# A change to a kernel

A Trainium2 kernel in Tile for eight cores. Each change is traced through the code before it is run; then its result is given, and at the end why.

## The reference

~~~python
import numpy as np
import jax
import jax.numpy as jnp
def _softmax(x, axis=-1):
    return jax.nn.softmax(x, axis=axis)
def _gelu(x):
    return jax.nn.gelu(x, approximate=True)
def _silu(x):
    return jax.nn.silu(x)
def _sigmoid(x):
    return jax.nn.sigmoid(x)
def _layernorm(x, axis=-1, eps=1e-05):
    m = jnp.mean(x, axis=axis, keepdims=True)
    v = jnp.var(x, axis=axis, keepdims=True)
    return (x - m) / jnp.sqrt(v + eps)
def _scatter_add(tgt, idx, src, axis=0):
    return tgt.at[idx].add(src)
def _segment_sum(src, seg, n):
    return jax.ops.segment_sum(src, seg, n)
kernel_name = 'mk_adj_preln_d1_adj_r2_0e4020'
def setup_float32(seed: int=0):
    np.random.seed(seed)
    _w = jnp.asarray
    def _rec_inputs():
        import jax
        import jax.numpy as jnp
        _gk = jax.random.key(0)
        x = -0.000929 + 1 * jax.random.normal(jax.random.fold_in(_gk, 1), (8192, 128), jnp.float32)
        _a = jax.random.bernoulli(jax.random.fold_in(_gk, 2), 0.000976562, (8192, 8192))
        _a = jnp.logical_or(_a, jnp.swapaxes(_a, -1, -2))
        _a = jnp.logical_or(_a, jnp.eye(8192, dtype=bool))
        _af = _a.astype(jnp.float32)
        adj = _af
        return (x, adj)
    x, adj = _rec_inputs()
    def _L0_gnn_setup():
        import jax, jax.numpy as jnp
        import numpy as np
        ALPHA = 0.2
        NEG_INF = -9000000000000000.0
        LN_EPS = 1e-05
        N = 2048
        IN_F = 128
        OUT_F = 128
        HEADS = 4
        HEAD_DIM = OUT_F // HEADS
        EDGE_PROB = 0.02
        key = jax.random.key(0)
        kx, ka, kw, kav = jax.random.split(key, 4)
        x = jax.random.normal(kx, (N, IN_F), dtype=jnp.float32)
        adj = jax.random.bernoulli(ka, EDGE_PROB, (N, N)).astype(jnp.float32)
        adj = jnp.maximum(adj, jnp.eye(N, dtype=jnp.float32))
        def xavier(k, shape, gain=1.414):
            fan_in, fan_out = (shape[0], shape[1])
            bound = gain * np.sqrt(6.0 / (fan_in + fan_out))
            return jax.random.uniform(k, shape, jnp.float32, -bound, bound)
        W = xavier(kw, (IN_F, OUT_F))
        a = xavier(kav, (2 * HEAD_DIM, 1))
        gamma = jnp.ones((OUT_F,), dtype=jnp.float32)
        beta = jnp.zeros((OUT_F,), dtype=jnp.float32)
        return {'x': x, 'adj': adj, 'W': W, 'a': a, 'gamma': gamma, 'beta': beta}
    _L0_gnn_all = _L0_gnn_setup()
    _L0_gnn_in = {k: v for k, v in _L0_gnn_all.items() if k in ('W', 'a', 'gamma', 'beta')}
    del _L0_gnn_all
    return {'x': x, 'adj': adj, 'L0_gnn_W': _L0_gnn_in['W'], 'L0_gnn_a': _L0_gnn_in['a'], 'L0_gnn_gamma': _L0_gnn_in['gamma'], 'L0_gnn_beta': _L0_gnn_in['beta']}
def reference_float32(x, adj, L0_gnn_W, L0_gnn_a, L0_gnn_gamma, L0_gnn_beta):
    import jax
    import jax.numpy as jnp
    def _L0_gnn_ref(x, adj, W, a, gamma, beta):
        import jax, jax.numpy as jnp
        import numpy as np
        ALPHA = 0.2
        NEG_INF = -9000000000000000.0
        LN_EPS = 1e-05
        N = 2048
        IN_F = 128
        OUT_F = 128
        HEADS = 4
        HEAD_DIM = OUT_F // HEADS
        EDGE_PROB = 0.02
        n = x.shape[0]
        head_dim = a.shape[0] // 2
        heads = W.shape[1] // head_dim
        h = (x @ W).reshape(n, heads, head_dim)
        src = jnp.einsum('nhd,d->nh', h, a[:head_dim, 0])
        dst = jnp.einsum('nhd,d->nh', h, a[head_dim:, 0])
        e = src[:, :, None] + dst.T[None, :, :]
        e = jnp.where(e > 0, e, ALPHA * e)
        mask = adj[:, None, :] > 0
        e = jnp.where(mask, e, NEG_INF)
        attn = jax.nn.softmax(e, axis=-1)
        out = jnp.einsum('nhm,mhd->nhd', attn, h)
        out = out.reshape(n, heads * head_dim)
        mu = jnp.mean(out, axis=-1, keepdims=True)
        var = jnp.var(out, axis=-1, keepdims=True)
        out = (out - mu) / jnp.sqrt(var + LN_EPS) * gamma + beta
        return out
    h = jnp.maximum(_layernorm(x, axis=-1), 0.0)
    x = x + _L0_gnn_ref(h, adj, L0_gnn_W, L0_gnn_a, L0_gnn_gamma, L0_gnn_beta)
    return x
_drawn_inputs = setup_float32
def setup_float32(seed=0):
    import zlib
    import numpy as np
    out = dict(_drawn_inputs(seed))
    spreads = {'L0_gnn_gamma': (1.0, 0.2), 'L0_gnn_beta': (0.0, 0.1)}
    factors = {}
    for name, (base, spread) in spreads.items():
        noise = np.random.default_rng([zlib.crc32(name.encode()), seed]).standard_normal(out[name].shape)
        drawn = base * np.exp(spread * noise) if base else spread * noise
        out[name] = jnp.asarray(drawn.astype(out[name].dtype))
    for name, factor in factors.items():
        out[name] = (out[name] * factor).astype(out[name].dtype)
    return out
def setup_inputs():
    return {k: jnp.asarray(v).astype(jnp.bfloat16) for k, v in setup_float32(0).items()}
def reference(**inputs):
    out = reference_float32(**{k: v.astype(jnp.float32) for k, v in inputs.items()})
    return jax.tree.map(lambda v: v.astype(jnp.bfloat16), out)
~~~

## The kernel

This version passes the check below.

~~~python
from concourse import mybir
import concourse.bass as bass
BF = mybir.dt.bfloat16
F32 = mybir.dt.float32
I32 = mybir.dt.int32
ACT = mybir.ActivationFunctionType
ALU = mybir.AluOpType
AX = mybir.AxisListType
P = 128
H = 4
D = 32
T = 8
R = 8
NB = R * T
FW = 33
GW = H * FW
GC = GW + H
EPS = 1e-5
NG = 4
NGRP = NB // NG
ORDER = [2 * r for r in range(R)] + [2 * r + 1 for r in range(R)]
B_IN_GROUP = {g: (0 if n == 0 else 1 if n % 3 == 2 else 2) for n, g in enumerate(ORDER)}
HEADS = [3, 2, 0, 1]
POS = [(s % 2) * 4 + s // 2 for s in range(T)]
def input_shard_spec():
    return {
        "adj": (("core_a", "core_b", "hbm"), None),
        "x": (("core_a", "core_b", "hbm"), None),
    }
def rsqrt(nc, pool, out, var, shape, tag):
    ve = pool.tile(shape, F32, name="ve" + tag)
    nc.vector.tensor_scalar(out=ve[:], in0=var, scalar1=EPS, scalar2=None, op0=ALU.add)
    ib = pool.tile(shape, I32, name="ib" + tag)
    nc.vector.tensor_scalar(
        out=ib[:], in0=ve[:].bitcast(I32), scalar1=1, scalar2=None, op0=ALU.logical_shift_right
    )
    nc.vector.tensor_scalar(
        out=out.bitcast(I32), in0=ib[:], scalar1=-1.0, scalar2=float(0x5F3759DF),
        op0=ALU.mult, op1=ALU.add,
    )
    nc.vector.tensor_scalar(out=ve[:], in0=ve[:], scalar1=-0.5, scalar2=None, op0=ALU.mult)
    t = pool.tile(shape, F32, name="nt" + tag)
    for _ in range(2):
        nc.vector.tensor_tensor(out=t[:], in0=out, in1=out, op=ALU.mult)
        nc.vector.tensor_tensor(out=t[:], in0=t[:], in1=ve[:], op=ALU.mult)
        nc.vector.scalar_tensor_tensor(
            out=out, in0=t[:], scalar=1.5, in1=out, op0=ALU.add, op1=ALU.mult
        )
def kernel(tc, ins, outs):
    nc = tc.nc
    adj, x = ins["adj"], ins["x"]
    W, a = ins["L0_gnn_W"], ins["L0_gnn_a"]
    gamma, beta = ins["L0_gnn_gamma"], ins["L0_gnn_beta"]
    out = outs[0]
    with (
        tc.sbuf_pool(name="const", bufs=1) as cp,
        tc.sbuf_pool(name="atp", bufs=6) as atp,
        tc.sbuf_pool(name="anp", bufs=3) as anp,
        tc.sbuf_pool(name="xp", bufs=2) as xpool,
        tc.sbuf_pool(name="pp", bufs=4) as ppool,
        tc.sbuf_pool(name="xgp", bufs=4) as xgpool,
        tc.sbuf_pool(name="pgp", bufs=4) as pgpool,
        tc.sbuf_pool(name="bp", bufs=4) as bpool,
    ):
        xj = cp.tile([P, T, P], BF, name="xj")
        nc.sync.dma_start(out=xj[:], in_=x[:, :].rearrange("(t p) f -> p t f", p=P))
        a_bc = cp.tile([P, 2, D], BF, name="a_bc")
        nc.scalar.dma_start(
            out=a_bc[:].rearrange("p s d -> p (s d)"),
            in_=a[:, :].rearrange("k o -> (o k)").partition_broadcast(P),
        )
        w_ext = cp.tile([P, 136], BF, name="w_ext")
        nc.sync.dma_start(out=w_ext[:, 0:128], in_=W[:, :])
        ebig = cp.tile([P, 3 * P], BF, name="ebig")
        nc.gpsimd.memset(ebig[:], 1.0)
        nc.gpsimd.affine_select(
            out=ebig[:], in_=ebig[:], compare_op=ALU.is_equal, fill=0.0,
            base=P, pattern=[[-1, 3 * P]], channel_multiplier=1,
        )
        ident = ebig[:, P : 2 * P]
        ones = cp.tile([P, P], BF, name="ones")
        nc.vector.memset(ones[:], 1.0)
        groups = {}
        def load_group(g):
            at = atp.tile([P, NG, T * P], BF, name="at")
            for u in range(2):
                nc.sync.dma_start_transpose(
                    out=at[:, :, u * 512 : (u + 1) * 512],
                    in_=adj[:, g * NG * P : (g + 1) * NG * P].rearrange("(m u) c -> u m c", u=2)[u],
                )
            groups.setdefault(g, [None, None])[0] = at
        def load_natural(g):
            nb = B_IN_GROUP[g]
            if nb == 0:
                groups[g][1] = False
                return
            an = anp.tile([P, T, nb * P], BF, name=f"an{nb}")
            c0 = (g + 1) * NG * P - nb * P
            for u in range(2):
                nc.sync.dma_start(
                    out=an[:].rearrange("p (b u) c -> u p b c", u=2)[u],
                    in_=adj[:, c0 : c0 + nb * P].rearrange("(b p u) c -> u p b c", p=P, u=2)[u],
                )
            groups[g][1] = an
        load_group(ORDER[0])
        xT = cp.tile([P, T * P], BF, name="xT")
        zT = cp.tile([P, T * P], BF, name="zT")
        stats = cp.tile([P, T, 6], F32, name="stats")
        mv = cp.tile([P, T, 2], F32, name="mv")
        rstd = cp.tile([P, T], F32, name="rstd")
        G_own = cp.tile([P, T, GC], BF, name="G_own")
        R_bc = cp.tile([P, H, T * P], BF, name="R_bc")
        rdiag = cp.tile([P, T, H, P], BF, name="rdiag")
        G = cp.tile([P, 2, R, T // 2, GC], BF, name="G")
        qall = cp.tile([P, 2, R, T // 2, H], F32, name="qall")
        neg1 = cp.tile([P, 1], F32, name="neg1")
        nc.vector.memset(neg1[:], -1.0)
        def warm(ps, n):
            for _ in range(n):
                nc.tensor.matmul(
                    ps[:].rearrange("p a b -> p (a b)")[:, 0:384], lhsT=ones[:], rhs=ebig[:],
                    start=True, stop=True, skip_group_check=True,
                )
        with tc.psum_pool(name="ps0", bufs=1) as ps0:
            px = ps0.tile([P, T * P], BF, name="px")
            pc = ps0.tile([P, T * P], F32, name="pc")
            pf = ps0.tile([P, T, 256], F32, name="pf")
            ph = ps0.tile([P, T, H], F32, name="ph")
            with tc.manual_schedule(engines={mybir.EngineType.DVE, mybir.EngineType.Activation, mybir.EngineType.PE}):
                center = cp.tile([P, P], BF, name="center")
                nc.vector.tensor_scalar(
                    out=center[:], in0=ident, scalar1=1.0, scalar2=-1.0 / P, op0=ALU.mult, op1=ALU.add
                )
                warm(pf, 6)
                for t in range(T):
                    nc.tensor.transpose(px[:, t * P : (t + 1) * P], xj[:, t, :], ident)
                for t in range(T):
                    nc.vector.bn_stats(out=stats[:, t, :], in_=xj[:, t, :])
                for t in range(T):
                    nc.vector.bn_aggr(out=mv[:, t, :], in_=stats[:, t, :])
                wa = cp.tile([P, 2, H, D], F32, name="wa")
                for s, half in ((0, 1), (1, 0)):
                    nc.vector.tensor_tensor(
                        out=wa[:, s],
                        in0=w_ext[:, 0:128].rearrange("p (h d) -> p h d", h=H),
                        in1=a_bc[:, half : half + 1, :].to_broadcast([P, H, D]),
                        op=ALU.mult,
                    )
                with nc.allow_low_precision("projection of W on a, used as a bf16 matmul operand"):
                    nc.vector.tensor_reduce(
                        out=w_ext[:, 128:136],
                        in_=wa[:].rearrange("p s h d -> p (s h) d"),
                        op=ALU.add,
                        axis=AX.X,
                    )
                for c in range(2):
                    cs = slice(c * 512, (c + 1) * 512)
                    nc.scalar.activation(out=xT[:, cs], in_=px[:, cs], func=ACT.Copy)
                    nc.tensor.matmul(pc[:, cs], lhsT=center[:], rhs=xT[:, cs], start=True, stop=True)
                for c in range(2):
                    cs = slice(c * 512, (c + 1) * 512)
                    nc.scalar.activation(out=zT[:, cs], in_=pc[:, cs], func=ACT.Relu)
                    for t in range(4 * c, 4 * c + 4):
                        nc.tensor.matmul(
                            pf[:, t, 0:136], lhsT=zT[:, t * P : (t + 1) * P], rhs=w_ext[:],
                            start=True, stop=True, skip_group_check=True,
                        )
                rsqrt(nc, cp, rstd[:], mv[:, :, 1], [P, T], "0")
                e = cp.tile([P, T, 8], F32, name="e")
                v = cp.tile([P, T, H], F32, name="v")
                vr = cp.tile([P, T, H], F32, name="vr")
                r_own = cp.tile([P, T, H], BF, name="r_own")
                nc.vector.tensor_tensor(
                    out=e[:], in0=pf[:, :, 128:136], in1=rstd[:].unsqueeze(2).to_broadcast([P, T, 8]), op=ALU.mult
                )
                nc.scalar.activation(out=v[:], in_=e[:, :, 0:4], func=ACT.Exp, scale=0.2)
                nc.scalar.activation(out=G_own[:, :, GW : GW + H], in_=e[:, :, 0:4], func=ACT.Exp, scale=0.8)
                nc.scalar.activation(out=r_own[:], in_=e[:, :, 4:8], func=ACT.Exp, scale=0.8)
                nc.vector.tensor_tensor(
                    out=vr[:], in0=v[:], in1=rstd[:].unsqueeze(2).to_broadcast([P, T, H]), op=ALU.mult
                )
                nc.vector.tensor_copy(
                    G_own[:, :, 0:GW].rearrange("p t (h k) -> p t h k", k=FW)[:, :, :, D : D + 1],
                    v[:].unsqueeze(3),
                )
                for c in range(2):
                    ts = slice(4 * c, 4 * c + 4)
                    nc.vector.tensor_tensor(
                        out=G_own[:, ts, 0:GW].rearrange("p t (h k) -> p t h k", k=FW)[:, :, :, 0:D],
                        in0=pf[:, ts, 0:128].rearrange("p t (h d) -> p t h d", d=D),
                        in1=vr[:, ts, :].unsqueeze(3).to_broadcast([P, 4, H, D]),
                        op=ALU.mult,
                    )
                rv = r_own[:].rearrange("p (b w) h -> p w b h", w=2)
                for u in range(2):
                    phv = ph[:].rearrange("p (b u) h -> p u b h", u=2)[:, u]
                    for w in range(2):
                        c0 = P * (1 - w) + u
                        nc.tensor.matmul(
                            phv, lhsT=ebig[:, c0 : c0 + 2 * P - 1 : 2], rhs=rv[:, w],
                            start=(u == 0 and w == 0), stop=(u == 1 and w == 1), skip_group_check=True,
                        )
                r_nat = cp.tile([P, T, H], BF, name="r_nat")
                nc.scalar.activation(out=r_nat[:], in_=ph[:], func=ACT.Copy)
                for h in HEADS:
                    eng = nc.gpsimd if h == HEADS[1] else nc.vector
                    eng.tensor_tensor(
                        out=rdiag[:, :, h, :],
                        in0=ident.unsqueeze(1).to_broadcast([P, T, P]),
                        in1=r_nat[:, :, h : h + 1].to_broadcast([P, T, P]),
                        op=ALU.mult,
                    )
        psA_cm = tc.psum_pool(name="psA", bufs=1)
        psA = psA_cm.__enter__()
        psY_cm = tc.psum_pool(name="psY", bufs=2)
        psY = psY_cm.__enter__()
        acc = psA.tile([P, T, 256], F32, name="acc")
        with tc.manual_schedule(engines={mybir.EngineType.Activation, mybir.EngineType.PE}):
            warm(acc, 3)
            for h in HEADS:
                pr = psY.tile([P, T * P], F32, name="y")
                for c in range(2):
                    nc.tensor.matmul(
                        pr[:, c * 512 : (c + 1) * 512], lhsT=ones[:],
                        rhs=rdiag[:].rearrange("p (b u) h c -> p u b h c", u=2)[:, c, :, h, :],
                        start=True, stop=True,
                    )
                nc.scalar.activation(out=R_bc[:, h, :], in_=pr[:], func=ACT.Copy)
                warm(acc, 1)
            warm(acc, 3)
        for g in ORDER[1:3]:
            groups[g] = [None, None]
            load_natural(g)
        with tc.collective(replica_groups=[list(range(R))], shared_outs=[G[:, 0], G[:, 1]], sems=2) as cc:
            for c in range(2):
                cc.remote_dma_broadcast_einops(
                    G[:, c].rearrange("p r t f -> p r (t f)"),
                    G_own[:, 4 * c : 4 * c + 4].rearrange("p t f -> p (t f)"),
                    remote_sem=cc.sems[c], repeat="R p f -> S p R f",
                )
            for c in range(2):
                cc.wait_inc(cc.sems[c], 16, acquire=[G[:, c]])
        nc.vector.tensor_copy(qall[:, 0], G[:, 0, :, :, GW:GC])
        def gcols(jb):
            r_, t_ = jb // T, jb % T
            return G[:, t_ // 4, r_, t_ % 4, :]
        def qcol(jb, n):
            r_, t_ = jb // T, jb % T
            return qall[:, t_ // 4, r_, t_ % 4, n : n + 1]
        a_jobs, b_jobs = [], []
        for g in ORDER:
            nb = B_IN_GROUP[g]
            for k in range(NG - nb):
                a_jobs.append((g, k))
            for k in range(nb):
                b_jobs.append((g, NG - nb + k, k))
        started = set()
        def first_of(s):
            bank = s // 2
            if bank in started:
                return False
            started.add(bank)
            return True
        def p_matmuls(p_ap, jb, h, pos, rhs):
            for s in range(T):
                nc.tensor.matmul(
                    acc[:, s, h * FW : (h + 1) * FW],
                    lhsT=p_ap[:, pos[s] * P : (pos[s] + 1) * P],
                    rhs=rhs[:, h * FW : (h + 1) * FW],
                    start=first_of(s), stop=False, skip_group_check=True,
                )
        def need(g, ahead, which):
            n = min(ORDER.index(g) + ahead, NGRP - 1)
            for x_ in ORDER[: n + 1]:
                if x_ not in groups:
                    groups[x_] = [None, None]
                if groups[x_][which] is None:
                    (load_group, load_natural)[which](x_)
        gb = cp.tile([P, 2, P], BF, name="gb")
        xi = cp.tile([P, T // 2, 2, P], BF, name="xi")
        def late_loads():
            nc.sync.dma_start(out=gb[:, 0, :], in_=gamma[:].partition_broadcast(P))
            nc.sync.dma_start(out=gb[:, 1, :], in_=beta[:].partition_broadcast(P))
            nc.sync.dma_start(out=xi[:], in_=x[:, :].rearrange("(b p u) f -> p b u f", p=P, u=2))
            nc.vector.tensor_copy(qall[:, 1], G[:, 1, :, :, GW:GC])
        events = []
        seq = 0
        def ev(t_, fn, *args):
            nonlocal seq
            events.append((t_, seq, fn, args))
            seq += 1
        live = {}
        def ts_max(dst, jb, h):
            nc.vector.tensor_scalar(
                out=dst, in0=R_bc[:, h, :], scalar1=qcol(jb, h), scalar2=1.0, op0=ALU.mult, op1=ALU.max,
            )
        def x_start(i, pn):
            g, k = a_jobs[i]
            need(g, 2, 0)
            for h in range(H - pn, H):
                xg = xgpool.tile([P, T * P], BF, name="xg")
                ts_max(xg[:], g * NG + k, h)
                live[("x", i, h)] = xg
        def a_start(i, pn):
            g, k = a_jobs[i]
            xm = xpool.tile([P, 3, T * P], BF, name="xm")
            for h in range(H - pn):
                ts_max(xm[:, h, :], g * NG + k, h)
            live[("xm", i)] = xm
        def a_mul(i, nd):
            g, k = a_jobs[i]
            xm = live.pop(("xm", i))
            pm = ppool.tile([P, 3, T * P], BF, name="pm")
            nc.vector.tensor_tensor(
                out=pm[:, 0:nd], in0=xm[:, 0:nd],
                in1=groups[g][0][:, k : k + 1, :].to_broadcast([P, nd, T * P]), op=ALU.mult,
            )
            live[("a", i)] = pm
        def g_start(i, h):
            g, k = a_jobs[i]
            pg = pgpool.tile([P, T * P], BF, name="pg")
            nc.gpsimd.tensor_tensor(out=pg[:], in0=live.pop(("x", i, h))[:], in1=groups[g][0][:, k, :], op=ALU.mult)
            live[("g", i, h)] = pg
        def a_end(i, h):
            g, k = a_jobs[i]
            jb = g * NG + k
            p_matmuls(live[("a", i)][:, h, :], jb, h, POS, gcols(jb))
        def g_end(i, h):
            g, k = a_jobs[i]
            p_matmuls(live.pop(("g", i, h))[:], g * NG + k, h, POS, gcols(g * NG + k))
        IDENT = list(range(T))
        def y_start(i, h, first):
            g, k, kb = b_jobs[i]
            jb = g * NG + k
            if first:
                need(g, 1, 1)
            an = groups[g][1]
            y = psY.tile([P, T * P], F32, name="y")
            for s in range(T):
                nc.tensor.matmul(
                    y[:, s * P : (s + 1) * P], lhsT=an[:, s, kb * P : (kb + 1) * P],
                    rhs=rdiag[:, s, h, :], start=s % 4 == 0, stop=s % 4 == 3, skip_group_check=True,
                )
            pb = bpool.tile([P, T * P], BF, name="pb")
            nc.scalar.activation(out=pb[:], in_=y[:], func=ACT.Relu, bias=neg1[:], scale=qcol(jb, h))
            live[("b", i, h)] = pb
        def b_end(i, h):
            g, k, kb = b_jobs[i]
            jb = g * NG + k
            p_matmuls(live.pop(("b", i, h))[:], jb, h, IDENT, gcols(jb))
        def a_term(i, n):
            g, k, kb = b_jobs[i]
            jb = g * NG + k
            need(g, 0, 0)
            for s in (2 * n, 2 * n + 1):
                nc.tensor.matmul(
                    acc[:, s, 0:GW], lhsT=groups[g][0][:, k, POS[s] * P : (POS[s] + 1) * P],
                    rhs=gcols(jb)[:, 0:GW],
                    start=first_of(s), stop=False, skip_group_check=True,
                )
        ev(20.0, late_loads)
        T_TS, T_PG = 0.397, 2.08
        T_TT = {2: 1.14, 3: 1.675}
        LAG = 1.6
        n_a, n_b = len(a_jobs), len(b_jobs)
        t_all = n_a * (H * T_TS + 2.5 * (T_TT[3] - T_TT[2]))
        pace = t_all / (n_b * H)
        tB = 0.6
        for i in range(n_b):
            for n, h in enumerate(HEADS):
                ev(tB - pace, y_start, i, h, n == 0)
                tB += pace
                ev(tB + 0.6, b_end, i, h)
                ev(tB + 0.6 + (9.0 if b_jobs[i][0] == ORDER[1] else 0.0), a_term, i, n)
        tD = tG = xready = 0.0
        pn = 2
        ev(-0.8, x_start, 0, pn)
        for i in range(n_a):
            nd = H - pn
            ev(tD, a_start, i, pn)
            tx = tD + T_TS * nd
            for n, h in enumerate(range(nd, H)):
                t0 = max(tG, xready + T_TS * (n + 1) + 0.1)
                tG = t0 + T_PG
                ev(t0, g_start, i, h)
                ev(tG + LAG, g_end, i, h)
            pn2 = 1 if tG > tD + 3.0 else 2
            if i + 1 < n_a:
                ev(tx, x_start, i + 1, pn2)
                xready = tx
                tx += T_TS * pn2
            ev(tx + 0.01, a_mul, i, nd)
            tD = tx + T_TT[nd]
            for h in range(nd):
                ev(tD + LAG + 0.45 * h, a_end, i, h)
            pn = pn2
        ET = mybir.EngineType
        with tc.manual_schedule(engines={ET.PE, ET.DVE, ET.Activation, ET.Pool, ET.SP}):
            for _, _, fn, args in sorted(events, key=lambda e: e[:2]):
                fn(*args)
            xb = cp.tile([P, T, P], F32, name="xb")
            nc.gpsimd.tensor_tensor(
                out=xb[:], in0=xi[:].rearrange("p b u f -> p (b u) f"),
                in1=gb[:, 1:2, :].to_broadcast([P, T, P]), op=ALU.add,
            )
        accv = acc[:, :, 0:GW].rearrange("p t (h k) -> p t h k", k=FW)
        res = cp.tile([P, T, P], BF, name="res")
        full = cp.tile([P, 2, R, 4 * P], BF, name="full")
        o = cp.tile([P, T, P], F32, name="o")
        with tc.manual_schedule(engines={ET.DVE}):
            for c in range(2):
                ts = slice(4 * c, 4 * c + 4)
                rec = cp.tile([P, 4, H], F32, name=f"rec{c}")
                nc.vector.reciprocal(rec[:].unsqueeze(3), accv[:, ts, :, D : D + 1])
                nc.vector.tensor_tensor(
                    out=o[:, ts, :].rearrange("p t (h d) -> p t h d", d=D), in0=accv[:, ts, :, 0:D],
                    in1=rec[:].unsqueeze(3).to_broadcast([P, 4, H, D]), op=ALU.mult,
                )
                st2 = cp.tile([P, 4, 6], F32, name=f"st2{c}")
                mv2 = cp.tile([P, 4, 2], F32, name=f"mv2{c}")
                for t in range(4):
                    nc.vector.bn_stats(out=st2[:, t, :], in_=o[:, 4 * c + t, :])
                for t in range(4):
                    nc.vector.bn_aggr(out=mv2[:, t, :], in_=st2[:, t, :])
                rstd2 = cp.tile([P, 4], F32, name=f"rstd2{c}")
                rsqrt(nc, cp, rstd2[:], mv2[:, :, 1], [P, 4], f"e{c}")
                for t in range(4):
                    s = 4 * c + t
                    nc.vector.scalar_tensor_tensor(
                        out=o[:, s, :], in0=o[:, s, :], scalar=mv2[:, t, 0:1], in1=gb[:, 0, :],
                        op0=ALU.subtract, op1=ALU.mult,
                    )
                for t in range(4):
                    s = 4 * c + t
                    nc.vector.scalar_tensor_tensor(
                        out=res[:, s, :], in0=o[:, s, :], scalar=rstd2[:, t : t + 1], in1=xb[:, s, :],
                        op0=ALU.mult, op1=ALU.add,
                    )
        psY_cm.__exit__(None, None, None)
        psA_cm.__exit__(None, None, None)
        with tc.collective(replica_groups=[list(range(R))], shared_outs=[full[:, 0], full[:, 1]], sems=2) as cc:
            for c in range(2):
                cc.remote_dma_broadcast_einops(
                    full[:, c], res[:, 4 * c : 4 * c + 4].rearrange("p t f -> p (t f)"),
                    remote_sem=cc.sems[c], repeat="R p f -> S p R f",
                )
            for c in range(2):
                cc.wait_inc(cc.sems[c], 16, acquire=[full[:, c]])
        for c in range(2):
            ov = out[:, :].rearrange("(r c b p u) f -> c p r b (u f)", r=R, c=2, b=2, p=P)[c]
            for b in range(2):
                eng = nc.sync if b == 0 else nc.scalar
                eng.dma_start(
                    out=ov[:, :, b, :],
                    in_=full[:, c].rearrange("p r (b w) -> p r b w", b=2)[:, :, b, :],
                )
~~~

## The check

Each version is built for the chip and then run in the instruction-level simulator with its race detector on. The run must end, and the outputs must be finite and agree with the reference within bounds. A version can fail by a data race, a semaphore race, a deadlock, NaN or inf, wrong values, a read of memory that it has not written, or a refusal by the build. The simulator fills memory that was never written with NaN and refuses most reads of bytes that still belong to an earlier tile. Tile gives a tile its slot at its first write; tiles of one tag take their slots in the order in which the code first writes them, while other ready work may be reordered; a deadlock over slots is found when the kernel is built.

## Change 1, to the kernel above

~~~diff
--- before.py
+++ after.py
@@ -14,7 +14,10 @@
 NB = R * T
 FW = 33
 GW = H * FW
-GC = GW + H
+GC = GW + 3 * H
+NORM2 = 11.0
+CLAMP = 38.0
+BIG = 1e30
 EPS = 1e-5
 NG = 4
 NGRP = NB // NG
@@ -80,6 +83,12 @@
         ident = ebig[:, P : 2 * P]
         ones = cp.tile([P, P], BF, name="ones")
         nc.vector.memset(ones[:], 1.0)
+        full = cp.tile([P, 2, R, 4 * P], BF, name="full")
+        ident32 = cp.tile([P, P], F32, name="ident32")
+        ones32 = cp.tile([P, P], F32, name="ones32")
+        Dm = cp.tile([P, T], F32, name="Dm")
+        dall = cp.tile([P, 2, R, T // 2, H], F32, name="dall")
+        nd = cp.tile([P, 2, R, T // 2, H], F32, name="nd")
         groups = {}
         def load_group(g):
             at = atp.tile([P, NG, T * P], BF, name="at")
@@ -153,10 +162,19 @@
                         op=ALU.add,
                         axis=AX.X,
                     )
+                sq = cp.tile([P, 8], BF, name="sq")
+                nc.vector.tensor_tensor(out=sq[:], in0=w_ext[:, 128:136], in1=w_ext[:, 128:136], op=ALU.mult)
                 for c in range(2):
                     cs = slice(c * 512, (c + 1) * 512)
                     nc.scalar.activation(out=xT[:, cs], in_=px[:, cs], func=ACT.Copy)
                     nc.tensor.matmul(pc[:, cs], lhsT=center[:], rhs=xT[:, cs], start=True, stop=True)
+                nc.tensor.matmul(
+                    pf[0:1, 0, 248:256], lhsT=ones[:, 0:1], rhs=sq[:], start=True, stop=True, skip_group_check=True,
+                )
+                n2 = cp.tile([1, 1], F32, name="n2")
+                nc.vector.tensor_reduce(out=n2[:], in_=pf[0:1, 0, 248:256], op=ALU.max, axis=AX.X)
+                unsafe = cp.tile([1, 1], I32, name="unsafe")
+                nc.vector.tensor_scalar(out=unsafe[:], in0=n2[:], scalar1=NORM2, scalar2=None, op0=ALU.is_gt)
                 for c in range(2):
                     cs = slice(c * 512, (c + 1) * 512)
                     nc.scalar.activation(out=zT[:, cs], in_=pc[:, cs], func=ACT.Relu)
@@ -173,9 +191,18 @@
                 nc.vector.tensor_tensor(
                     out=e[:], in0=pf[:, :, 128:136], in1=rstd[:].unsqueeze(2).to_broadcast([P, T, 8]), op=ALU.mult
                 )
-                nc.scalar.activation(out=v[:], in_=e[:, :, 0:4], func=ACT.Exp, scale=0.2)
-                nc.scalar.activation(out=G_own[:, :, GW : GW + H], in_=e[:, :, 0:4], func=ACT.Exp, scale=0.8)
-                nc.scalar.activation(out=r_own[:], in_=e[:, :, 4:8], func=ACT.Exp, scale=0.8)
+                ec = cp.tile([P, T, 8], F32, name="ec")
+                nc.vector.tensor_scalar(
+                    out=ec[:], in0=e[:], scalar1=CLAMP, scalar2=-CLAMP, op0=ALU.min, op1=ALU.max
+                )
+                nc.gpsimd.tensor_copy(G_own[:, :, GW + H : GW + 2 * H], e[:, :, 0:4])
+                nc.gpsimd.tensor_tensor(
+                    out=G_own[:, :, GW + 2 * H : GC], in0=e[:, :, 0:4], in1=G_own[:, :, GW + H : GW + 2 * H],
+                    op=ALU.subtract,
+                )
+                nc.scalar.activation(out=v[:], in_=ec[:, :, 0:4], func=ACT.Exp, scale=0.2)
+                nc.scalar.activation(out=G_own[:, :, GW : GW + H], in_=ec[:, :, 0:4], func=ACT.Exp, scale=0.8)
+                nc.scalar.activation(out=r_own[:], in_=ec[:, :, 4:8], func=ACT.Exp, scale=0.8)
                 nc.vector.tensor_tensor(
                     out=vr[:], in0=v[:], in1=rstd[:].unsqueeze(2).to_broadcast([P, T, H]), op=ALU.mult
                 )
@@ -227,7 +254,12 @@
                     )
                 nc.scalar.activation(out=R_bc[:, h, :], in_=pr[:], func=ACT.Copy)
                 warm(acc, 1)
-            warm(acc, 3)
+            warm(acc, 1)
+            for b in range(4):
+                nc.tensor.matmul(
+                    acc[:, 2 * b : 2 * b + 2, :].rearrange("p a b -> p (a b)"), lhsT=ebig[:, 0:P], rhs=xT[:, 0:512],
+                    start=True, stop=False, skip_group_check=True,
+                )
         for g in ORDER[1:3]:
             groups[g] = [None, None]
             load_natural(g)
@@ -240,7 +272,7 @@
                 )
             for c in range(2):
                 cc.wait_inc(cc.sems[c], 16, acquire=[G[:, c]])
-        nc.vector.tensor_copy(qall[:, 0], G[:, 0, :, :, GW:GC])
+        nc.vector.tensor_copy(qall[:, 0], G[:, 0, :, :, GW : GW + H])
         def gcols(jb):
             r_, t_ = jb // T, jb % T
             return G[:, t_ // 4, r_, t_ % 4, :]
@@ -254,21 +286,96 @@
                 a_jobs.append((g, k))
             for k in range(nb):
                 b_jobs.append((g, NG - nb + k, k))
-        started = set()
-        def first_of(s):
-            bank = s // 2
-            if bank in started:
-                return False
-            started.add(bank)
-            return True
         def p_matmuls(p_ap, jb, h, pos, rhs):
             for s in range(T):
                 nc.tensor.matmul(
                     acc[:, s, h * FW : (h + 1) * FW],
                     lhsT=p_ap[:, pos[s] * P : (pos[s] + 1) * P],
                     rhs=rhs[:, h * FW : (h + 1) * FW],
-                    start=first_of(s), stop=False, skip_group_check=True,
-                )
+                    start=False, stop=False, skip_group_check=True,
+                )
+        def slow_path():
+            M = full[:].rearrange("p c r w -> p (c r w)").bitcast(F32).rearrange("p (h n) -> p h n", h=H)
+            nc.vector.tensor_copy(ident32[:], ident)
+            nc.vector.memset(ones32[:], 1.0)
+            nc.vector.tensor_tensor(
+                out=dall[:], in0=G[:, :, :, :, GW + H : GW + 2 * H], in1=G[:, :, :, :, GW + 2 * H : GC], op=ALU.add
+            )
+            nc.vector.tensor_scalar(out=nd[:], in0=dall[:], scalar1=CLAMP, scalar2=-CLAMP, op0=ALU.min, op1=ALU.max)
+            nc.vector.tensor_scalar(out=nd[:], in0=nd[:], scalar1=-0.2, scalar2=None, op0=ALU.mult)
+            def col(tile, jb, h):
+                r_, t_ = jb // T, jb % T
+                return tile[:, t_ // 4, r_, t_ % 4, h : h + 1]
+            def over_partitions(cols):
+                y = psY.tile([P, T * P], F32, name="y")
+                for c in range(2):
+                    dg = pgpool.tile([P, T * P], BF, name="pg")
+                    dgv = dg[:].bitcast(F32).rearrange("p (t c) -> p t c", t=4)
+                    nc.vector.tensor_tensor(
+                        out=dgv, in0=ident32[:].unsqueeze(1).to_broadcast([P, 4, P]),
+                        in1=cols[:, 4 * c : 4 * c + 4].unsqueeze(2).to_broadcast([P, 4, P]), op=ALU.mult,
+                    )
+                    nc.tensor.matmul(
+                        y[:, c * 512 : (c + 1) * 512], lhsT=ones32[:], rhs=dgv, start=True, stop=True,
+                    )
+                return y
+            Uv, t32 = [
+                xpool.tile([P, 3, T * P], BF, name="xm")[:, 0:2, :].rearrange("p a n -> p (a n)").bitcast(F32)
+                for _ in range(2)
+            ]
+            def masks():
+                for jb in range(NB):
+                    A = xgpool.tile([P, T * P], BF, name="xg")
+                    for u in range(2):
+                        nc.sync.dma_start_transpose(
+                            out=A[:, u * 512 : (u + 1) * 512],
+                            in_=adj[:, jb * P : (jb + 1) * P].rearrange("(m u) c -> u m c", u=2)[u],
+                        )
+                    nc.vector.tensor_scalar(out=Uv, in0=A[:], scalar1=BIG, scalar2=-BIG, op0=ALU.mult, op1=ALU.add)
+                    yield jb
+            S = []
+            for h in range(H):
+                y = over_partitions(e[:, :, 4 + h])
+                sh = ppool.tile([P, 3, T * P], BF, name="pm")
+                S.append(sh[:, 0:2, :].rearrange("p a n -> p (a n)").bitcast(F32))
+                nc.vector.tensor_copy(
+                    S[h].rearrange("p (u m) -> p u m", u=2), y[:].rearrange("p (m u) -> p u m", u=2)
+                )
+            nc.vector.memset(M, -BIG)
+            for jb in masks():
+                for h in range(H):
+                    nc.vector.scalar_tensor_tensor(
+                        out=M[:, h], in0=Uv, scalar=col(dall, jb, h), in1=M[:, h], op0=ALU.add, op1=ALU.max
+                    )
+            for h in range(H):
+                y = psY.tile([P, T * P], F32, name="y")
+                for t in range(T):
+                    nc.tensor.transpose(y[:, t * P : (t + 1) * P], M[:, h, t * P : (t + 1) * P], ident32[:])
+                nc.vector.tensor_reduce(
+                    out=Dm[:], in_=y[:].rearrange("p (t c) -> p t c", t=T), op=ALU.max, axis=AX.X
+                )
+                y = over_partitions(Dm[:])
+                nc.vector.tensor_tensor(out=M[:, h], in0=S[h], in1=y[:], op=ALU.add)
+                nc.vector.scalar_tensor_tensor(
+                    out=M[:, h], in0=M[:, h], scalar=0.2, in1=M[:, h], op0=ALU.mult, op1=ALU.max
+                )
+            for jb in masks():
+                for h in range(H):
+                    nc.vector.tensor_scalar(
+                        out=t32, in0=S[h], scalar1=col(dall, jb, h), scalar2=None, op0=ALU.add
+                    )
+                    nc.vector.scalar_tensor_tensor(
+                        out=t32, in0=t32, scalar=0.2, in1=t32, op0=ALU.mult, op1=ALU.max
+                    )
+                    nc.vector.tensor_tensor(out=t32, in0=t32, in1=M[:, h], op=ALU.subtract)
+                    nc.vector.tensor_tensor(out=t32, in0=t32, in1=Uv, op=ALU.add)
+                    pb = bpool.tile([P, T * P], BF, name="pb")
+                    nc.scalar.activation(out=pb[:], in_=t32, func=ACT.Exp, bias=col(nd, jb, h))
+                    p_matmuls(pb[:], jb, h, POS, gcols(jb))
+            nc.vector.memset(G[:], 0.0)
+        flag = nc.values_load(unsafe[0:1, 0:1], min_val=0, max_val=1)
+        with tc.If(flag > 0, preferred_fallthrough_block=False):
+            slow_path()
         def need(g, ahead, which):
             n = min(ORDER.index(g) + ahead, NGRP - 1)
             for x_ in ORDER[: n + 1]:
@@ -282,7 +389,7 @@
             nc.sync.dma_start(out=gb[:, 0, :], in_=gamma[:].partition_broadcast(P))
             nc.sync.dma_start(out=gb[:, 1, :], in_=beta[:].partition_broadcast(P))
             nc.sync.dma_start(out=xi[:], in_=x[:, :].rearrange("(b p u) f -> p b u f", p=P, u=2))
-            nc.vector.tensor_copy(qall[:, 1], G[:, 1, :, :, GW:GC])
+            nc.vector.tensor_copy(qall[:, 1], G[:, 1, :, :, GW : GW + H])
         events = []
         seq = 0
         def ev(t_, fn, *args):
@@ -356,7 +463,7 @@
                 nc.tensor.matmul(
                     acc[:, s, 0:GW], lhsT=groups[g][0][:, k, POS[s] * P : (POS[s] + 1) * P],
                     rhs=gcols(jb)[:, 0:GW],
-                    start=first_of(s), stop=False, skip_group_check=True,
+                    start=False, stop=False, skip_group_check=True,
                 )
         ev(20.0, late_loads)
         T_TS, T_PG = 0.397, 2.08
@@ -405,7 +512,6 @@
             )
         accv = acc[:, :, 0:GW].rearrange("p t (h k) -> p t h k", k=FW)
         res = cp.tile([P, T, P], BF, name="res")
-        full = cp.tile([P, 2, R, 4 * P], BF, name="full")
         o = cp.tile([P, T, P], F32, name="o")
         with tc.manual_schedule(engines={ET.DVE}):
             for c in range(2):
~~~

### Trace

1. The hunks, in order.
 - Constants: `GC` goes from 136 to 144, widening `G_own` and `G`; `NORM2`, `CLAMP` and `BIG` are new.
 - `full` moves up; `ident32`, `ones32`, `Dm`, `dall` and `nd` are new in `cp`.
 - `sq`, a one-row matmul into `pf[0:1, 0, 248:256]`, `n2`, `unsafe`.
 - `ec` clamps `e`; two GpSimd writes into `G_own`; the exps read `ec`.
 - Two warm matmuls go, and four matmuls write every bank of `acc`.
 - The `qall` copies take `GW : GW + H`.
 - `first_of` is gone; all matmuls onto `acc` have `start=False`.
 - `slow_path` (tags `xm`, `xg`, `pm`, `pg`, `pb`, `y`) sits under `tc.If(flag > 0, ...)`.
 - The late `full` is removed.

2. Width of `G`. 132 + 4 + 4 + 4 = 144. Columns 0:132 come from the two DVE writers (feature columns and column `D`), 132:136 from the ACT exp, 136:140 from the GpSimd copy, and 140:144 from the subtract. Every column that the broadcast sends is therefore written, on all 8 tiles. Both copies into `qall` name four columns, matching `H`. `gcols` consumers slice `h * FW : (h + 1) * FW` or `0:GW`, at most 132, so the new columns never enter a matmul.

3. GpSimd operands: `e` is an SBUF tile in `cp`, and `G_own` is SBUF too, so no PSUM is involved. The subtract reads what the copy just wrote, on the same partitions, hence the same Q7 core; the stale-read hazard in the Trainium skill's GPSIMD page concerns a different core's partitions. The collective reads `G_own` whole, so Tile's tracking makes it depend on both writes.

4. The probe matmul. `sq` is [128, 8] bf16 and `ones[:, 0:1]` gives one output row. `pf` is 8192 bytes, four banks; `px`, `pc` and `ph` take 1, 2 and 1, total 8, unchanged. Does the DVE read of `pf[0:1, 0, 248:256]` collide with the first `pf[:, t, 0:136]` matmul in the same bank? They touch one tensor and one bank from two engines, a pair that Tile serializes. PE then waits for `n2`. DVE order is `w_ext` reduce, `sq`, `n2`; `n2` needs only the probe matmul, which precedes the `pf` matmuls on PE. No cycle results. The later `start=True` clears bits only, and `n2` has already read its data; `e` reads columns 128:136, away from 248.

5. Zeroing `acc`. `ebig` is 1 where 128 + p - col = 0, so col = p + 128; columns 0:128 are all zero. The product with finite `xT[:, 0:512]` is zero. Bank b=0 covers `acc[:, 0:2, :]`, 2 * 256 * 4 = 2048 bytes; b=3 covers tiles 6 and 7. Each matmul is 512 columns on 128 partitions, so data is zero and all bits are set. Later `start=False` matmuls add onto zero. For the first trip `p_matmuls` at s=0, s=1 adds in bank 0; at s=7 in bank 3. The `warm(acc, ...)` matmuls, which leave nonzero data in bank 0, come earlier on PE and are overwritten.

6. Is the branch taken? `W` is uniform within 1.414 * sqrt(6/256) = 0.2165, variance 0.0156; `a` within 1.414 * sqrt(6/65) = 0.43, variance 0.0615. A column of the projection has expected squared norm 128 * 32 * 0.0156 * 0.0615, about 3.9, with perhaps 15 to 20 percent spread. The maximum of eight should stay near 5 or 6, under 11. `flag` is 0. The same `W` and `a` reach all cores, so no core diverges.

7. The clamp. relu of a layernormed row has squared norm at most 128, so |e| <= sqrt(128 * 11) = 37.5 < 38 when the flag is 0. `ec` equals `e` on the fast path; values are unchanged.

8. Space, since memory is close. Constants rounded to 32 bytes: `xj` through `ones` 3488; `full` 16384 gives 19872; `ident32`, `ones32`, `Dm`, `dall`, `nd` 3104 gives 22976; `xT`, `zT` 27072; `stats`, `mv`, `rstd` 27360; `G_own` 2304 gives 29664; `R_bc`, `rdiag` 46048; `G` 18432 gives 64480; `qall`, `neg1` 65536; `center`, `wa` 66816; `sq`, `n2`, `unsafe` 66912; first rsqrt 67008; `e`, `ec`, `v`, `vr`, `r_own`, `r_nat` 67904; `gb`, `xi` 70464; `xb`, `res`, `o` 80704; tail tiles 640 gives 81344. Pools: `at` 49152, `an1` 6144, `an2` 12288, `xm` 12288, `pm` 24576, `xg`, `pg`, `pb` 8192 each: 129024. The sum is 210368. The Trainium skill's SBUF page leaves 224 KiB minus 16 KiB, about 208 KiB, so about 2,400 bytes remain.

9. Slots inside the branch. `xm` has 2 slots for `Uv` and `t32`, first written in that order; `pm` has 4 for the four `S`; `xg`, `pg`, `pb` rotate with consumers following at once. `y` has 2: the transpose `y` is reduced into `Dm` before `over_partitions(Dm[:])` writes the next. No earlier holder of these tags survives except the `pr` tiles, drained by ACT. Later events take the slots after the branch.

10. Build legality of the branch. `M` is 8192 bf16, so 4096 fp32 as 4 by 1024. `dgv` is 512 fp32, one bank's worth. fp32 transpose goes to fp32 `y`; `S[h]` + `y` has one PSUM input. Scalars and biases are [P, 1] fp32. The mask transposes are 2-byte into SBUF.

11. Names. Does the later `nd = H - pn` break `slow_path`, which reads `nd` by closure? The call `slow_path()` stands before that loop, so `nd` is still the tile. `a_mul` takes its own parameter.

12. `full` before the second collective. The branch's `M` accesses precede it and name the same tile, so the collective is ordered after them. Its contents come from the collective writes, awaited with `acquire=[full[:, c]]`. The flag itself is written by DVE from `n2` before `values_load`; a cross-engine read Tile tracks. How the builder lowers `values_load` and the jump is not printed.

13. Weighing. No certain fault appears. The riskiest new access is accumulation with `start=False` everywhere, closed by the four `start=True` matmuls on `ebig[:, 0:P]`. The residual risk is a build refusal inside the long branch or over the roughly 2,400 spare bytes. The forecast is a pass.

Verdict before the run: it passes the check (chance of passing: 79 in 100).

### Result

The version passed the check.

## Why change 1 passed

A near version produced NaN or inf:

~~~text
concourse.bass_interp.WorkerFailure: Worker process crashed during simulation: 4 (exit code 1)
Worker 4 raised bass_rust.NonfiniteError: G_own_142 has 5 nan elements, 0.006781684027777778%
~~~

From that version to this one:

~~~diff
--- before.py
+++ after.py
@@ -88,4 +88,5 @@
         ones32 = cp.tile([P, P], F32, name="ones32")
         Dm = cp.tile([P, T], F32, name="Dm")
+        dall = cp.tile([P, 2, R, T // 2, H], F32, name="dall")
         nd = cp.tile([P, 2, R, T // 2, H], F32, name="nd")
         groups = {}
@@ -195,5 +196,9 @@
                     out=ec[:], in0=e[:], scalar1=CLAMP, scalar2=-CLAMP, op0=ALU.min, op1=ALU.max
                 )
-                nc.gpsimd.tensor_copy(G_own[:, :, GW + H : GC].bitcast(F32), e[:, :, 0:4])
+                nc.gpsimd.tensor_copy(G_own[:, :, GW + H : GW + 2 * H], e[:, :, 0:4])
+                nc.gpsimd.tensor_tensor(
+                    out=G_own[:, :, GW + 2 * H : GC], in0=e[:, :, 0:4], in1=G_own[:, :, GW + H : GW + 2 * H],
+                    op=ALU.subtract,
+                )
                 nc.scalar.activation(out=v[:], in_=ec[:, :, 0:4], func=ACT.Exp, scale=0.2)
                 nc.scalar.activation(out=G_own[:, :, GW : GW + H], in_=ec[:, :, 0:4], func=ACT.Exp, scale=0.8)
@@ -294,6 +299,8 @@
             nc.vector.tensor_copy(ident32[:], ident)
             nc.vector.memset(ones32[:], 1.0)
-            G32 = G[:, :, :, :, GW + H : GC].bitcast(F32)
-            nc.vector.tensor_scalar(out=nd[:], in0=G32, scalar1=CLAMP, scalar2=-CLAMP, op0=ALU.min, op1=ALU.max)
+            nc.vector.tensor_tensor(
+                out=dall[:], in0=G[:, :, :, :, GW + H : GW + 2 * H], in1=G[:, :, :, :, GW + 2 * H : GC], op=ALU.add
+            )
+            nc.vector.tensor_scalar(out=nd[:], in0=dall[:], scalar1=CLAMP, scalar2=-CLAMP, op0=ALU.min, op1=ALU.max)
             nc.vector.tensor_scalar(out=nd[:], in0=nd[:], scalar1=-0.2, scalar2=None, op0=ALU.mult)
             def col(tile, jb, h):
@@ -339,5 +346,5 @@
                 for h in range(H):
                     nc.vector.scalar_tensor_tensor(
-                        out=M[:, h], in0=Uv, scalar=col(G32, jb, h), in1=M[:, h], op0=ALU.add, op1=ALU.max
+                        out=M[:, h], in0=Uv, scalar=col(dall, jb, h), in1=M[:, h], op0=ALU.add, op1=ALU.max
                     )
             for h in range(H):
@@ -356,5 +363,5 @@
                 for h in range(H):
                     nc.vector.tensor_scalar(
-                        out=t32, in0=S[h], scalar1=col(G32, jb, h), scalar2=None, op0=ALU.add
+                        out=t32, in0=S[h], scalar1=col(dall, jb, h), scalar2=None, op0=ALU.add
                     )
                     nc.vector.scalar_tensor_tensor(
~~~

The place most easily broken is the pair of lines that put the unclamped scores into the bf16 tile `G_own` for the broadcast. The near version wrote them as raw fp32: `G_own[:, :, GW + H : GC].bitcast(F32)`. Each fp32 then occupies two bf16 elements. Its low mantissa half is an arbitrary bit pattern, and read as bf16 it is NaN whenever the exponent bits are all ones and the seven mantissa bits are not all zero.

The message counts 5 NaN in `G_own`. 5 is 0.00678 % of 73728 = 128 * 4 * 144, one `G_own[:, 4 * c : 4 * c + 4]`, so the check likely fired on a broadcast source. That half holds 128 * 4 * 4 = 2048 low halves; at 254 NaN patterns in 65536, about 8 are expected.

The passing lines store a rounded bf16 value with `tensor_copy`, then the remainder with `op=ALU.subtract`. Both are true finite bf16 numbers, and `slow_path` rebuilds the score in `dall` with `op=ALU.add`. The deciding rule follows from the message and that count of bf16 elements: the simulator tests data for finiteness in the dtype in which it is read, bf16 here. The broadcast goes from one bf16 tile to another without a cast, so harm on a chip is not expected; not run.

The trace in hindsight. The forecast was right. Steps 2 and 3 came nearest: all eight added columns are accounted for and the two GpSimd writes are legal. Neither asks whether those columns hold finite bf16 values, which is what failed in the near version, and step 13 named the `acc` accumulation as riskiest instead.

Step 1 is too wide where it says that all matmuls onto `acc` have `start=False`: the `warm(acc, ...)` matmuls and the four on `ebig[:, 0:P]` have `start=True`, as step 13 says of the four. Step 8 recounts to 210368, leaving about 2,400 bytes.

Step 6 rests on an estimate, and step 12 on unprinted lowering of `values_load`. The pass settles the build doubts of step 13, space and the branch. It does not show which way the branch went, since `slow_path` is meant to give the same result.

To carry over. When fp32 values are packed into a bf16 tile through a bitcast, check whether the simulator later reads that tile as bf16, because the low halves can be NaN patterns; a rounded value plus its remainder stays finite.
